# A change to a kernel

A Trainium2 kernel in raw Bass. Each change is traced through the code before it is run; then its result is given, and at the end why.

## The inputs

From the reference program:

~~~python
kernel_name = 'mk_macaron_d4_jaxref_r8_a52e1c'
~~~

The reference program's inputs, by name, type and shape:

~~~text
L0_attn_x: float32 [8, 256, 128]
L0_attn_w_qkv: float32 [128, 384]
L0_attn_w_out: float32 [128, 128]
L0_ffn_wqkv: float32 [2, 128, 1536]
L0_ffn_q_scale: float32 [2, 64]
L0_ffn_k_scale: float32 [2, 64]
L0_ffn_wo: float32 [2, 512, 128]
L0_ffn_ln_g: float32 [2, 128]
L0_ffn_ln_b: float32 [2, 128]
L0_ffn_w1: float32 [2, 128, 682]
L0_ffn_b1: float32 [2, 682]
L0_ffn_w2: float32 [2, 341, 128]
L0_ffn_b2: float32 [2, 128]
L1_attn_w_qkv: float32 [128, 384]
L1_attn_b_qkv: float32 [384]
L1_attn_w_out: float32 [128, 128]
L1_attn_b_out: float32 [128]
L1_ffn_W_fc: float32 [512, 128]
L1_ffn_W_proj: float32 [128, 512]
L2_attn_random_phases: float32 [128]
L2_attn_W_mag: float32 [128, 128]
L2_attn_b_mag: float32 [128]
L2_attn_W_q: float32 [128, 128]
L2_attn_b_q: float32 [128]
L2_attn_ln_g: float32 [512]
L2_attn_ln_b: float32 [512]
L2_attn_W1: float32 [256, 512]
L2_attn_b1: float32 [256]
L2_attn_W2: float32 [128, 256]
L2_attn_b2: float32 [128]
L2_ffn_W: float32 [128, 128]
L2_ffn_b: float32 [128]
L2_ffn_V_r: float32 [128, 32]
L2_ffn_C: float32 [128, 32]
L3_attn_gamma: float32 [128]
L3_attn_w_qkva: float32 [384, 128]
L3_ffn_ln1_g: float32 [128]
L3_ffn_ln1_b: float32 [128]
L3_ffn_ln2_g: float32 [128]
L3_ffn_ln2_b: float32 [128]
L3_ffn_mha_wq: float32 [2, 128, 16, 8]
L3_ffn_mha_bq: float32 [2, 16, 8]
L3_ffn_mha_wk: float32 [2, 128, 16, 8]
L3_ffn_mha_bk: float32 [2, 16, 8]
L3_ffn_mha_wv: float32 [2, 128, 16, 8]
L3_ffn_mha_bv: float32 [2, 16, 8]
L3_ffn_mha_wo: float32 [2, 16, 8, 128]
L3_ffn_mha_bo: float32 [2, 128]
L3_ffn_mha_rw: float32 [128, 2]
L3_ffn_mha_rb: float32 [2]
L3_ffn_ffn_rw: float32 [128, 8]
L3_ffn_ffn_rb: float32 [8]
L3_ffn_fw1: float32 [8, 128, 256]
L3_ffn_fw2: float32 [8, 256, 128]
~~~

## The kernel

This version passes the check below. Parts that the changes do not touch are left out, as marked.

~~~python
from contextlib import ExitStack
import numpy as np
import concourse.bass as bass
from concourse import mybir
F32 = mybir.dt.float32
BF16 = mybir.dt.bfloat16
U32 = mybir.dt.uint32
ALU = mybir.AluOpType
ACT = mybir.ActivationFunctionType
AXX = mybir.AxisListType.X
P = 128
BATCH, SEQ = 8, 256
# ... lines 13 to 15 left out
PER = CHUNK // SEQ
BANK = 512
BANKS = 8
MASKED = -3.0e38
DEPTH, L0_HEADS, L0_DIM, WINDOW = 2, 8, 64, 64
INNER = L0_HEADS * L0_DIM
# ... lines 22 to 24 left out
HEADS, KD = 16, P // 16
M_EXPERTS, EXPERTS, TOP_K, FF = 2, 8, 2, 2 * P
RANK = 32
def packed(parts):
    at, out = 0, {}
# ... lines 30 to 47 left out
PARTS, STACKS = 3, 4
SLOTS = ((0, 2), (1, 1), (2, 0), (0, 1), (1, 0), (0, 0))
# ... lines 50 to 64 left out
        self.sem, self.base = sem, base
# ... lines 66 to 69 left out
        self.eng, self.sem, self.n = eng, sem, 0
# ... lines 71 to 73 left out
    def wait_ge(self):
        self.eng.wait_ge(self.sem, self.n)
class Arena:
    def __init__(self, whole, columns):
        self.whole, self.columns, self.used = whole, columns, 0
    def take(self, columns, rows=P):
        at = self.used
# ... lines 81 to 83 left out
    def take_bf16(self, columns, rows=P):
        return self.take((columns + 1) // 2, rows).bitcast(BF16)
# ... lines 86 to 91 left out
class Kern:
    def __init__(self, nc, ctx, ins, out):
        self.nc, self.ctx, self.ins, self.out = nc, ctx, ins, out
        self.X = self.sbuf("residual", [P, TOKENS])
        self.X0 = self.sbuf("stream", [P, TOKENS])
# ... lines 97 to 107 left out
        self.ps = ctx.enter_context(nc.psum_tensor("ps", [P, BANKS, BANK], F32))
# ... lines 109 to 115 left out
        self.mask_q, self.mask_k = self.masks_b[:, 0:3 * P], self.masks_b[:, 3 * P:6 * P]
        self.local = self.masks_b[:, 6 * P:6 * P + SEQ]
    def sem(self, name):
        return self.ctx.enter_context(self.nc.semaphore(name))
    def sbuf(self, name, shape, dtype=F32):
        return self.ctx.enter_context(self.nc.sbuf_tensor(name, shape, dtype))
# ... lines 122 to 132 left out
    def K(self, name):
        at, n = CONST[name]
        return self.const[:, at:at + n]
    def C(self, name):
        return self.cols[:, COL[name]:COL[name] + 1]
    def wp(self, group, name):
        at, n = W[group][name]
        return self.wt[group][:, at:at + n]
    def mm(self, o, lhsT, rhs, start=True, stop=True):
        return self.nc.tensor.matmul(o, lhsT, rhs, start=start, stop=stop, skip_group_check=True)
# ... lines 143 to 146 left out
    def sig(self, name, per):
        return self.k.flag(name, per)
    def wait_ge(self, eng, flag, n):
        if n > 0:
            eng.wait_ge(flag.sem, flag.at(n))
# ... lines 152 to 162 left out
    def __init__(self, k, src, dst, eps, sq, sd, scale=None, shift=None):
        super().__init__(k, "norm")
        self.src, self.dst, self.eps, self.sq, self.sd, self.scale, self.shift = src, dst, eps, sq, sd, scale, shift
        self.centered, self.squared, self.summed = self.sig("centered", NCHUNK), self.sig("squared", NCHUNK), self.sig("summed", NCHUNK)
        self.logged, self.inverted = self.sig("logged", NCHUNK), self.sig("inverted", NCHUNK)
        self.done = self.sig("done", NCHUNK)
    def sig(self, name, per):
        return self.k.flag(f"norm_{name}", per)
    def wait_done(self, eng, c):
        self.wait_ge(eng, self.done, c + 1)
    def tensor(self, eng, src_ready=None):
        k, ps = self.k, self.k.ps
# ... lines 175 to 183 left out
        k, ps, S = self.k, self.k.ps, self.k.nc.scalar
# ... lines 185 to 195 left out
    def vector(self, eng, ch, each=None):
        k, ps, V = self.k, self.k.ps, self.k.nc.vector
# ... lines 198 to 227 left out
class L0Attend(Stage):
    GROUPS, BLOCKS, TILES = 2 * BATCH, 8, 4
    def __init__(self, k, l):
# ... lines 231 to 233 left out
        self.H = [a.take(CHUNK) for _ in range(2)]
# ... lines 235 to 245 left out
        self.mx, self.negm, self.total, self.rinv = ([a.take(8) for _ in range(2)] for _ in range(4))
        C, N, G = NCHUNK, self.BLOCKS * NCHUNK, self.GROUPS
# ... lines 248 to 253 left out
        self.valued, self.v_copied = self.sig("valued", self.TILES * C), self.sig("v_copied", self.TILES * C)
        self.scored, self.topped, self.weighed, self.o_copied = (self.sig(n, G) for n in ("scored", "topped", "weighed", "o_copied"))
        self.exped, self.inverted, self.scaled, self.turned, self.turn_copied = (
            self.sig(n, 2 * G) for n in ("exped", "inverted", "scaled", "turned", "turn_copied"))
        self.summed, self.added = self.sig("summed", BATCH), self.sig("added", BATCH)
# ... lines 259 to 270 left out
    def bank(self, G, at):
# ... lines 272 to 291 left out
        c, at = v // self.TILES, v % self.TILES * P
# ... lines 293 to 303 left out
    def score(self, eng, G):
        k, ps, mm = self.k, self.k.ps, self.k.mm
        b, g, at = G // 2, G % 2, G // 2 % PER * SEQ
# ... lines 307 to 312 left out
        for half in range(2):
            for j in range(4):
                rows = slice(32 * j, 32 * j + 32)
                mm(ps[:, j, 0:P], y[rows, 2 * g + half, at:at + P], y[rows, 4 + 2 * g + half, at:at + P], start=False, stop=half == 1)
        for half in range(2):
            for w in range(2):
                q0 = at + P + w * WINDOW
                for j in range(4):
                    rows = slice(32 * j, 32 * j + 32)
# ... lines 322 to 324 left out
    def keys(self, y, w):
# ... lines 326 to 337 left out
                o = k.nc.tensor.transpose(k.ps[:, 6, (2 * j + t) * P:(2 * j + t + 1) * P], self.prob[G % 2][:, 2 * p + j, t, :], k.K("ident"))
        o.then_inc(self.turned.sem, 1)
    def weigh(self, eng, G):
        k, mm = self.k, self.k.mm
# ... lines 342 to 345 left out
        for p in range(2):
            pt = self.probT[(2 * G + p) % 4]
# ... lines 348 to 359 left out
        k, ps = self.k, self.k.ps
# ... lines 361 to 377 left out
                    o = k.nc.tensor.transpose(ps[:, 7, x * P:(x + 1) * P], self.sums[:, x * P:(x + 1) * P], k.K("ident"))
# ... lines 379 to 399 left out
                o = k.nc.tensor.transpose(k.ps[:, 7, at:at + P], self.wide[b][:, wide:wide + P], k.K("ident"))
        o.then_inc(self.spread.sem, 1)
    def exps(self, eng, G, p):
        k, S = self.k, self.k.nc.scalar
# ... lines 404 to 408 left out
        for j in (2 * p, 2 * p + 1):
            for t in range(2):
                at = 2 * j + t
                o = S.activation(self.prob[G % 2][:, j, t, :], k.ps[:, j, t * P:(t + 1) * P], ACT.Exp, bias=self.negm[G % 2][:, at:at + 1],
                                 scale=rn[:, 2 * (b % PER) + t, 4 * g + j:4 * g + j + 1], accum_out=self.total[G % 2][:, at:at + 1])
# ... lines 414 to 426 left out
        k, ps, S = self.k, self.k.ps, self.k.nc.scalar
# ... lines 428 to 474 left out
        G, at = q // 2, q % 2 * 4
# ... lines 476 to 480 left out
        V = self.k.nc.vector
        V.memset(dv[:, :, 0:1], 0.0)
        V.tensor_copy(dv[:, :, 1:SEQ], sv[:, :, 0:SEQ - 1]).then_inc(self.high_shifted.sem, 1)
    def vector(self, eng, ch):
        k, ps, V, l = self.k, self.k.ps, self.k.nc.vector, self.l
# ... lines 486 to 494 left out
        for G in self.steps():
# ... lines 496 to 509 left out
            if c is not None:
                rows = ps[:, 7, :].rearrange("p (x m d) -> p x m d", x=4, m=4)[:, :, :, 0:4]
# ... lines 512 to 537 left out
        V, rn, s, t = self.k.nc.vector, self.rn[c % 2], self.norms2, self.trial
# ... lines 539 to 559 left out
    def scale(self, eng, q):
# ... lines 561 to 591 left out
class L0Glu(Stage):
# ... lines 593 to 602 left out
        self.down, self.added = self.sig("down", NCHUNK), self.sig("added", NCHUNK)
    def tensor(self, eng, ch):
        k, ps, mm = self.k, self.k.ps, self.k.mm
# ... lines 606 to 627 left out
    def scalar(self, eng, ch):
        k, ps, S = self.k, self.k.ps, self.k.nc.scalar
# ... lines 630 to 632 left out
        for c in range(NCHUNK):
            for j, (at, n) in enumerate(HID_BLOCKS):
# ... lines 635 to 637 left out
                S.activation(self.g[u % 2][0:n, :], ps[0:n, 2 * (u % 2) + 1, :], ACT.Gelu,
                             bias=k.C(f"L0_b1{self.l}_{3 + j}")[0:n, :]).then_inc(self.gelued.sem, 1)
    def vector(self, eng, ch):
        k, ps, V = self.k, self.k.ps, self.k.nc.vector
# ... lines 642 to 661 left out
class L0Scan(Stage):
# ... lines 663 to 670 left out
        self.keys, self.values, self.queries = (self.sig(n, NCHUNK) for n in ("keys", "values", "queries"))
        self.copied = self.sig("copied", 2 * NCHUNK)
        self.keyed, self.added = self.sig("keyed", 2 * NCHUNK), self.sig("added", NCHUNK)
        self.weighed, self.out, self.done = self.sig("weighed", 2 * NCHUNK), self.sig("out", NCHUNK), self.sig("done", NCHUNK)
    def tensor(self, eng, ch):
        k, ps, mm = self.k, self.k.ps, self.k.mm
# ... lines 677 to 708 left out
    def scalar(self, eng, ch):
        k, ps, S = self.k, self.k.ps, self.k.nc.scalar
# ... lines 711 to 714 left out
        for c in range(NCHUNK):
            self.wait_ge(eng, self.keys, c + 1)
            S.activation(self.k1[:, chunk(c)], ps[:, 0, :], ACT.Copy).then_inc(self.copied.sem, 1)
            S.activation(self.t2[:, chunk(c)], ps[:, 1, :], ACT.Copy).then_inc(self.copied.sem, 1)
    def vector(self, eng, ch):
        k, ps, V = self.k, self.k.ps, self.k.nc.vector
# ... lines 721 to 724 left out
        for n in range(NCHUNK + 1):
            c = n - 1
            if c >= 0:
                k1, t2, cum = self.k1[:, chunk(c)], self.t2[:, chunk(c)], self.cum[:, chunk(c)]
                self.wait_ge(eng, self.added, c + 1)
# ... lines 730 to 733 left out
                V.tensor_tensor(k1, cum, ps[:, 4, :], ALU.mult).then_inc(self.weighed.sem, 1)
                V.tensor_tensor(t2, cum, ps[:, 5, :], ALU.mult).then_inc(self.weighed.sem, 1)
# ... lines 736 to 741 left out
            if c >= 0:
                X = k.X[:, chunk(c)]
                self.wait_ge(eng, self.out, c + 1)
                V.tensor_tensor(X, X, ps[:, 6 + c % 2, :], ALU.add).then_inc(self.done.sem, 1)
    def gpsimd(self, eng, ch):
        G = self.k.nc.gpsimd
        for c in range(NCHUNK):
            self.wait_ge(eng, self.keyed, 2 * c + 2)
            G.tensor_tensor(self.kv[:, chunk(c)], self.k1[:, chunk(c)], self.t2[:, chunk(c)], ALU.add).then_inc(self.added.sem, 1)
class Spike(Stage):
# ... lines 752 to 760 left out
        self.down, self.copied, self.added = (self.sig(n, NCHUNK) for n in ("down", "copied", "added"))
        self.spiked, self.counted = (self.sig(n, SPIKE_STEPS * NCHUNK) for n in ("spiked", "counted"))
    def tensor(self, eng, ch):
        k, ps, mm = self.k, self.k.ps, self.k.mm
# ... lines 765 to 767 left out
        for c in range(NCHUNK):
            self.norm.wait_done(eng, max(c, 1))
            for j in range(4):
                self.wait_ge(eng, self.relued, 4 * c + j - 3)
                mm(ps[:, j, :], k.wp("L1f", "fcT")[:, j * P:(j + 1) * P], self.h[:, chunk(c)]).then_inc(self.up.sem, 1)
# ... lines 773 to 783 left out
    def count(self, eng, c):
        k = self.k
        self.norm.wait_done(eng, 3)
        self.wait_ge(eng, self.added, c - 1)
# ... lines 788 to 791 left out
        k, ps, S = self.k, self.k.ps, self.k.nc.scalar
# ... lines 793 to 804 left out
        k, V = self.k, self.k.nc.vector
# ... lines 806 to 825 left out
    def add(self, eng, c):
        k, X = self.k, self.k.X[:, chunk(c)]
        self.wait_ge(eng, self.counted, SPIKE_STEPS * (c + 1))
        k.nc.vector.scalar_tensor_tensor(X, k.ps[:, 6 + c % 2, :], 0.5 / SPIKE_STEPS, X, ALU.mult, ALU.add).then_inc(self.added.sem, 1)
class SmallHeads(Stage):
    PAIRS, QUADS, LAG = HEADS // 2, HEADS // 4, 25
    STACKS, ROWS = STACKS, KD * len(SLOTS)
    def __init__(self, k, name, group, tag, members, causal):
        super().__init__(k, name)
        a = self.arena
        self.group, self.tag, self.members, self.units, self.causal = group, tag, members, BATCH * members, causal
        self.h = a.take(TOKENS)
        self.whole = [a.take(TOKENS) for _ in range(self.STACKS)]
        self.buffer2 = self.whole[2:4]
        self.stacks = [t.bitcast(BF16).rearrange("p (x g s) -> p x g s", x=2, g=self.PAIRS) for t in self.whole]
        self.q, self.kk = [t[:, 0] for t in self.stacks], [t[:, 1] for t in self.stacks]
# ... lines 842 to 848 stand in the diff
        self.mx_parts = [a.take_bf16(2 * PARTS * HEADS).rearrange("p (x a g) -> p x a g", x=4, a=PARTS) for _ in range(2)]
        self.mx_rows = [a.take_bf16(SEQ, PARTS * HEADS) for _ in range(2)]
        self.pt = [a.take(2 * BANK).rearrange("p (h c) -> p h c", h=2) for _ in range(4)]
        self.raw = a.take(BANK)
        self.rinv = a.take(2 * HEADS).rearrange("p (a j) -> p a j", j=2)
        self.ctx = a.take(2 * P)
# ... lines 855 to 867 stand in the diff
        self.summed, self.added = self.sig("summed", BATCH), self.sig("added", BATCH)
        self.loads = 2 * len(RUNS)
        turns = [(U + self.STACKS - 1 - i) // self.STACKS for i in range(self.STACKS)]
        self.parts_out = [self.sig(f"parts_out{i}", 16 * n) for i, n in enumerate(turns)]
# ... lines 872 to 886 stand in the diff
        return self.is_unit(u) and u % self.members == self.members - 1
    def wait_out(self, eng, u):
        self.wait_ge(eng, self.added, (u + 1) // self.members)
# ... lines 890 to 973 stand in the diff
                    self.wait_ge(eng, self.v_copied, u + 1)
                    self.wait_ge(eng, self.raw_copied, u)
                c, j = x // 2, x % 2
                for t, (st, cnt, at) in enumerate(((0, SEQ, 0), (SEQ - self.n1, self.n1, SEQ))):
                    for f in range(4):
                        h = 4 * x + f
                        v = self.va[u % 3][:, t * HEADS + h, (KD + 1) * (1 - j):(KD + 1) * (3 - j)]
                        o = mm(ps[32 * f:32 * f + 2 * (KD + 1), 6, c * SEQ + st:c * SEQ + st + cnt], v,
                               self.pt[(2 * w + f // 2) % 4][:, f % 2, at:at + cnt], start=j == 0 and t == 0, stop=j == 1 and t == 1)
                o.then_inc(self.weighed.sem, 1)
# ... lines 984 to 1022 stand in the diff
                self.wait_ge(eng, self.weighed, w + 1)
                self.wait_ge(eng, self.turned, u)
                S.activation(self.raw, ps[:, 6, :], ACT.Copy).then_inc(self.raw_copied.sem, 1)
    def heads_vector(self, eng, ch):
        ps, V = self.k.ps, self.k.nc.vector
        for s, k, i in self.steps():
            if self.is_unit(k):
                self.wait_ge(eng, self.scored, s + 1)
                if i == 0:
                    self.wait_ge(eng, self.mx_split, k - 1)
                at = self.PAIRS * (i % 2) + i // 2
# ... lines 1034 to 1045 stand in the diff
                ch.wait_ge()
# ... lines 1047 to 1054 stand in the diff
        for s, k, i in self.steps():
# ... lines 1056 to 1062 stand in the diff
                mx, parts = self.mx[u % 2], self.mx_parts[u % 2]
                self.wait_ge(eng, self.topped, HEADS * (u + 1))
                self.wait_ge(eng, self.mx_turned, u - 1)
                mx = mx.rearrange("p t (e g) -> p (t e) g", e=2)
                ch.did(G.tensor_copy(parts[:, :, 0, :], mx))
                ch.wait_ge()
                ch.did(G.tensor_tensor(self.mx_rest, mx, parts[:, :, 0, :], ALU.subtract))
# ... lines 1070 to 1074 left out
            if i == 0 and self.is_unit(u):
                qk = self.qk[u % 2]
                self.wait_ge(eng, self.biased, u + 1)
                if u:
                    out = self.parts_out[(u - 1) % self.STACKS]
                    eng.wait_ge(out.sem, out.at(16 * ((u - 1) // self.STACKS + 1)))
# ... lines 1081 to 1090 left out
    def sync(self, eng):
        U = self.units
        for k in range(-2, U + 1):
            u = k - 1
            if self.is_unit(u):
                st, stacked = self.q[u % self.STACKS], self.mx_stacked[u % self.STACKS]
                self.wait_ge(eng, self.mx_copied, u + 1)
                for e in range(2):
                    row, at = 64 * e + self.ROWS, e * PARTS * self.PAIRS
                    eng.dma_start(st[row:row + PARTS], self.mx_rows[u % 2][at:at + PARTS * self.PAIRS, :]).then_inc(stacked.sem, 16)
            u = k + 2
            if self.is_unit(u):
                i, turn = u % self.STACKS, u // self.STACKS
# ... lines 1104 to 1106 left out
                    eng.wait_ge(stacked.sem, stacked.at(16 * self.loads * turn))
                eng.dma_start(scratch[0:2 * PARTS].rearrange("a p s -> p a s"), self.parts).then_inc(out.sem, 16)
                eng.wait_ge(out.sem, out.at(16 * (turn + 1)))
                if u == 2:
                    self.last_norm.wait_done(eng, 3)
# ... lines 1112 to 1118 stand in the diff
                    for e in range(2):
                        row = 64 * e + KD * slot
                        pair = rows[e, 0:2 * apart].rearrange("(x r) c -> r x c", x=2)
                        eng.dma_start(to[row:row + n], pair[0:n]).then_inc(stacked.sem, 16)
    def member(self, u):
        return slice(u % self.members * P, (u % self.members + 1) * P)
    def tokens(self, u):
        return slice(u // self.members * SEQ, (u // self.members + 1) * SEQ)
# ... lines 1127 to 1142 left out
class L1Attend(SmallHeads):
# ... lines 1144 to 1146 left out
    def tensor(self, eng, ch):
        self.norm.tensor(eng)
        if self.r == 0:
            eng.wait_ge(self.k.loaded["L1a"], 16)
# ... lines 1151 to 1159 left out
        self.heads_vector(eng, ch)
    def gpsimd(self, eng, ch):
        self.clear_values(eng, ch)
        self.heads_gpsimd(eng, ch)
    def values_scalar(self, u):
# ... lines 1165 to 1176 stand in the diff
        a = self.arena
        self.wf, self.half_b = a.take(P), a.take(1)
        self.h, self.y = a.take(TOKENS), a.take(TOKENS)
        self.norm = Norm(k, k.X, self.h, "eps5", a.take(TOKENS), a.take(TOKENS))
# ... lines 1181 to 1183 left out
        k, ps, mm = self.k, self.k.ps, self.k.mm
# ... lines 1185 to 1194 left out
    def scalar(self, eng, ch):
        k, ps, S = self.k, self.k.ps, self.k.nc.scalar
# ... lines 1197 to 1201 left out
        for c in range(NCHUNK):
            self.wait_ge(eng, self.up, c + 1)
            S.activation(self.y[:, chunk(c)], ps[:, 2 * c, :], ACT.Identity, bias=self.half_b, scale=0.5).then_inc(self.copied.sem, 1)
    def vector(self, eng, ch):
        k, V = self.k, self.k.nc.vector
# ... lines 1207 to 1216 left out
class L2Attend(Stage):
    def __init__(self, k):
# ... lines 1219 to 1228 left out
        self.wx, self.tr, self.ti, self.mr, self.mi, self.am, self.kk, self.ang, self.dev = (a.take(n) for _ in range(9))
# ... lines 1230 to 1232 left out
        N = NCHUNK
# ... lines 1234 to 1243 left out
    def tensor(self, eng, ch):
        k, ps, mm = self.k, self.k.ps, self.k.mm
# ... lines 1246 to 1248 left out
        for c in range(NCHUNK):
            self.norm.wait_done(eng, c)
            mm(ps[:, 2 * c, :], k.wp("L2", "magT"), self.h[:, chunk(c)])
            mm(ps[:, 2 * c + 1, :], k.wp("L2", "qT"), self.h[:, chunk(c)]).then_inc(self.projected.sem, 1)
# ... lines 1253 to 1257 left out
        for n in range(NCHUNK + 1):
            c = n - 1
            ctx, old = self.ctxb[n % 2], self.ctxb[c % 2]
            if c >= 0:
# ... lines 1262 to 1266 left out
                m.then_inc(self.summed.sem, 1)
# ... lines 1268 to 1281 left out
            if c >= 0:
                self.wait_ge(eng, self.gelued, 2 * c + 2)
                self.wait_ge(eng, self.added, c - 1)
# ... lines 1285 to 1290 left out
    def sines(self, eng, n, r, sin_out, cos_out):
        S = self.k.nc.scalar
# ... lines 1293 to 1296 left out
        S.activation(cos_out, cos_out, ACT.Sin, bias=self.quarter, scale=-1.0).then_inc(self.sined.sem, 1)
    def scalar(self, eng, ch):
        k, ps, S = self.k, self.k.ps, self.k.nc.scalar
        self.norm.scalar(eng)
        for c in range(NCHUNK):
            self.wait_ge(eng, self.projected, c + 1)
            S.activation(self.mag[:, chunk(c)], ps[:, 2 * c, :], ACT.Sigmoid, bias=k.C("bmag")).then_inc(self.sigmoided.sem, 1)
# ... lines 1304 to 1306 left out
        for n in range(NCHUNK + 1):
            c = n - 1
            old = self.ctxb[c % 2]
            if n < NCHUNK:
                self.wait_ge(eng, self.accumulated, n + 1)
                S.activation(self.am, self.am, ACT.Ln, bias=k.C("eps8"), scale=5.0).then_inc(self.am_logged.sem, 1)
# ... lines 1313 to 1335 left out
        V = self.k.nc.vector
# ... lines 1337 to 1348 left out
        k, V = self.k, self.k.nc.vector
# ... lines 1350 to 1356 left out
        V, mag = self.k.nc.vector, self.mag[:, chunk(n)]
# ... lines 1358 to 1363 left out
        V, x = self.k.nc.vector, self.k.X[:, chunk(c)]
        self.wait_ge(eng, self.down, c + 1)
        V.scalar_tensor_tensor(x, self.k.ps[:, 4 + 2 * (c % 2), :], self.k.C("L2_b2"), x, ALU.add, ALU.add).then_inc(self.added.sem, 1)
    def vector(self, eng, ch):
        k, ps, V = self.k, self.k.ps, self.k.nc.vector
# ... lines 1369 to 1390 left out
        for n in range(NCHUNK + 1):
            c = n - 1
            ctx, old = self.ctxb[n % 2], self.ctxb[c % 2]
# ... lines 1394 to 1431 left out
    def gpsimd(self, eng, ch):
        G = self.k.nc.gpsimd
        self.wait_ge(eng, self.sined, 1)
        for n in range(NCHUNK):
            ctx, hc = self.ctxb[n % 2], self.h[:, chunk(n)]
# ... lines 1437 to 1449 left out
class L3Scan(Stage):
    BANKS = (0, 2, 4), (6, 1, 3)
    def __init__(self, k):
# ... lines 1453 to 1458 left out
        N = NCHUNK
        (self.squared, self.summed, self.clamped, self.logged, self.rooted, self.scaled, self.projected, self.gated, self.opened, self.held) = (
            self.sig(x, N) for x in ("squared", "summed", "clamped", "logged", "rooted", "scaled", "projected", "gated", "opened", "held"))
    def tensor(self, eng, ch):
        k, ps, mm = self.k, self.k.ps, self.k.mm
# ... lines 1464 to 1474 left out
    def scalar(self, eng, ch):
        k, ps, S = self.k, self.k.ps, self.k.nc.scalar
# ... lines 1477 to 1480 left out
        for c in range(NCHUNK):
            sd = self.sd[:, chunk(c)]
            self.wait_ge(eng, self.clamped, c + 1)
            S.activation(sd, sd, ACT.Ln, bias=k.C("zero")).then_inc(self.logged.sem, 1)
            self.wait_ge(eng, self.logged, c + 1)
            S.activation(sd, sd, ACT.Exp, scale=-0.5).then_inc(self.rooted.sem, 1)
# ... lines 1487 to 1489 left out
    def vector(self, eng, ch):
        k, ps, V = self.k, self.k.ps, self.k.nc.vector
# ... lines 1492 to 1496 left out
        for c in range(NCHUNK):
            self.wait_ge(eng, self.summed, c + 1)
            V.tensor_scalar(self.sd[:, chunk(c)], ps[:, 2 * c + 1, :], float(P), 1e-24, ALU.mult, ALU.max).then_inc(self.clamped.sem, 1)
        for c in range(NCHUNK):
            h = self.h[:, chunk(c)]
            self.wait_ge(eng, self.rooted, c + 1)
            V.tensor_tensor(h, h, self.sd[:, chunk(c)], ALU.mult).then_inc(self.scaled.sem, 1)
# ... lines 1504 to 1516 left out
class Router:
    def __init__(self, stage, n, lo, e, probs, rep, mean, small):
        self.s, self.n, self.lo, self.e, self.probs, self.rep, self.mean, self.small = stage, n, lo, e, probs, rep, mean, small
        self.meaned, self.summed, self.shifted, self.exped = (stage.sig(x, 1) for x in ("route_meaned", "route_summed", "route_shifted", "route_exped"))
    def tensor(self, eng):
        s, k = self.s, self.s.k
        if s.r == 0:
            eng.wait_ge(k.loaded["L3m"], 16)
# ... lines 1525 to 1527 left out
        m.then_inc(self.summed.sem, 1)
    def scalar(self, eng):
        self.s.wait_ge(eng, self.shifted, 1)
        self.s.k.nc.scalar.activation(self.probs, self.probs, ACT.Exp).then_inc(self.exped.sem, 1)
# ... lines 1532 to 1535 left out
    def vector(self, eng, ch):
        s, k, V, e, mx = self.s, self.s.k, self.s.k.nc.vector, self.e, self.small
        v = self.probs.rearrange("p (b e) -> p b e", e=e)
        if s.r == 0:
            eng.wait_ge(k.loaded["L3m"], 16)
        ch.wait_ge()
        V.tensor_scalar(self.mean, self.mean, 1.0 / SEQ, None, ALU.mult)
        V.tensor_copy(self.rep[:, 0:e, :], k.wp("L3m", "rw")[:, self.lo:self.lo + e].unsqueeze(2).to_broadcast([P, e, P])).then_inc(self.meaned.sem, 1)
        s.wait_ge(eng, self.summed, 1)
# ... lines 1545 to 1549 left out
        V.tensor_tensor(v, v, mx.unsqueeze(2).to_broadcast([P, BATCH, e]), ALU.subtract).then_inc(self.shifted.sem, 1)
        s.wait_ge(eng, self.exped, 1)
# ... lines 1552 to 1557 left out
class L3Attend(SmallHeads):
# ... lines 1559 to 1565 left out
        mean, small, self.bop = (a.take(BATCH) for _ in range(3))
        self.bvp = a.take(M * BATCH)
# ... lines 1568 to 1572 left out
    def tensor(self, eng, ch):
# ... lines 1574 to 1576 left out
        if self.r == 0:
            eng.wait_ge(self.k.loaded["L3m"], 16)
        self.heads_tensor(eng)
    def route_tensor(self, eng):
        self.wait_ge(eng, self.biased, 1)
# ... lines 1582 to 1588 left out
    def vector(self, eng, ch):
        k, V = self.k, self.k.nc.vector
# ... lines 1591 to 1598 left out
        for m in range(M_EXPERTS):
            o = V.tensor_scalar(self.bvp.rearrange("p (b e) -> p b e", e=M_EXPERTS)[:, :, m:m + 1], mpv[:, :, m:m + 1], k.C(f"vL3_{m}"), None, ALU.mult)
# ... lines 1601 to 1603 left out
    def gpsimd(self, eng, ch):
        self.clear_values(eng, ch)
        self.heads_gpsimd(eng, ch)
    def values_scalar(self, u):
        return self.k.nc.scalar.activation(self.va[u % 3][:, :, KD + 1:2 * KD + 1], self.k.ps[:, 7, 0:2 * P].rearrange("p (n d) -> p n d", d=KD),
# ... lines 1609 to 1623 stand in the diff
        a = self.arena
        work = (a.take(TOKENS), a.take(TOKENS))
        self.n2 = a.take(TOKENS)
        self.norm = Norm(k, k.X0, self.n2, "eps6", *work, "ln2_g", "ln2_b")
        rep = work[0][:, 0:EXPERTS * P].rearrange("p (e c) -> p e c", e=EXPERTS)
        mean, self.small = (a.take(BATCH) for _ in range(2))
        self.ep = k.probs[:, 0:EXPERTS * BATCH]
        self.router = Router(self, self.n2, M_EXPERTS, EXPERTS, self.ep, rep, mean, self.small)
# ... lines 1632 to 1637 left out
        N = TOP_K * BATCH
# ... lines 1639 to 1642 left out
    def tensor(self, eng, ch):
# ... lines 1644 to 1647 left out
        N = TOP_K * BATCH
        for n in range(N + 2):
# ... lines 1650 to 1657 left out
            if u >= 0:
                b, x = u // TOP_K, u % TOP_K
                self.wait_ge(eng, self.gated, u + 1)
                self.wait_ge(eng, self.added, b - 1)
# ... lines 1662 to 1673 left out
    def vector(self, eng, ch):
        k, ps, V = self.k, self.k.ps, self.k.nc.vector
        E, N = EXPERTS, TOP_K * BATCH
# ... lines 1677 to 1710 left out
        for n in range(N + 2):
# ... lines 1712 to 1716 left out
            if u >= 0 and u % TOP_K == TOP_K - 1:
# ... lines 1718 to 1720 left out
                TT(k.X0[:, bs], k.X0[:, bs], ps[:, 4 + b % 2, 0:SEQ], ALU.add).then_inc(self.added.sem, 1)
                self.wait_ge(eng, self.added, b + 1)
                V.scalar_tensor_tensor(k.X[:, bs], k.X0[:, bs], 0.5, k.X[:, bs], ALU.mult, ALU.add)
    def gpsimd(self, eng, ch):
        G = self.k.nc.gpsimd
        self.wait_ge(eng, self.rows_ready, 1)
        for n in range(TOP_K * BATCH):
            b, x = n // TOP_K, n % TOP_K
            rows = self.row_no[:, x * BATCH + b:x * BATCH + b + 1]
            eng.indirect_dma_start(self.chosen[n], None, self.k.ins["experts"], bass.IndirectOffsetOnAxis(ap=rows, axis=0)).then_inc(self.arrived[n].sem, 16)
# ... lines 1731 to 1739 left out
def program(nc, ins, out, stages=tuple(range(12))):
    with ExitStack() as ctx:
# ... lines 1742 to 1746 left out
        with nc.Block() as block:
            @block.sync
            def _(eng):
                eng.dma_start(k.X[:], ins["x"]).then_inc(k.loaded["x"], 16)
# ... lines 1751 to 1809 left out
def constants():
# ... lines 1811 to 1815 left out
    causal = np.where(j > i, MASKED, 0.0)
# ... lines 1817 to 1821 left out
    later = np.where((key > inside + WINDOW) | (key < inside), MASKED, 0.0)
    later = np.where(i < WINDOW, np.roll(later, WINDOW, 1), later)
# ... lines 1824 to 1862 left out
def layout(a):
# ... lines 1864 to 1868 left out
    for l in range(DEPTH):
# ... lines 1870 to 1880 left out
        wo = a["L0_ffn_wo"][l].reshape(4, P, P).transpose(1, 0, 2).reshape(P, INNER)
# ... lines 1882 to 1890 left out
    weighed = np.arange(P).reshape(2, 2, 4, KD).transpose(0, 2, 1, 3).reshape(P)
# ... lines 1892 to 1947 left out
~~~

## The check

Each version is built for the chip and then run in the instruction-level simulator with its race detector on. The run must end, and the outputs must be finite and agree with the reference within bounds. A version can fail by a data race, a semaphore race, a deadlock, NaN or inf, wrong values, a read of memory that it has not written, or a refusal by the build. The simulator fills memory that was never written with NaN and refuses most reads of bytes that still belong to an earlier tile. The race detector takes semaphore waits and drains, with what follows from them, as order. Queue order serves between TensorE's matmuls and transposes, except in the row-tile case below; on another engine it does not order a compute instruction's write after an earlier compute instruction's read, whatever the distance. It also counts as data races, when nothing orders them, two engines on one PSUM bank and 32-partition quadrant, reads included; two matmuls from different row tiles of one tiling mode into one bank and quadrant; and two Pool instructions in which different Q7 cores both read or both write the same 16 partitions, the cores being counted from each operand's start partition. A wait on an engine's compute instruction covers its earlier compute instructions. Most reads of SBUF or PSUM bytes last written under another tensor's name are refused, padding included.

## Change 1, to the kernel above

~~~diff
--- before.py
+++ after.py
@@ -842,7 +842,7 @@
         self.qk = [a.take(2 * SEQ).rearrange("p (x s) -> p x s", x=2) for _ in range(2)]
         self.rest = a.take(2 * SEQ).rearrange("p (x s) -> p x s", x=2)
         self.parts = a.take_bf16(2 * PARTS * SEQ).rearrange("p (a s) -> p a s", a=2 * PARTS)
-        self.masked = a.take_bf16(2 * 3 * P).rearrange("p (e s) -> p e s", e=2)
+        self.masked = a.take_bf16(3 * 3 * P).rearrange("p (e s) -> p e s", e=3)
         self.va = [a.take(2 * HEADS * 3 * (KD + 1)).rearrange("p (n d) -> p n d", n=2 * HEADS) for _ in range(3)]
         self.mx = [a.take(2 * HEADS).rearrange("p (t h) -> p t h", t=2) for _ in range(2)]
         self.mx_rest = a.take(2 * HEADS).rearrange("p (x g) -> p x g", x=4)
@@ -855,13 +855,14 @@
         self.ctxT = [a.take(SEQ) for _ in range(2)]
         self.scale = float(1.0 / np.sqrt(np.float32(KD)))
         self.n1 = P if causal else SEQ
+        self.later = 2 if causal else 0
         U, H = self.units, HEADS
         self.cleared, self.opened = self.sig("cleared", 1), self.sig("opened", 1)
         self.projected, self.biased, self.low = (self.sig(n, U) for n in ("projected", "biased", "low"))
         self.valued, self.v_copied = self.sig("valued", U), self.sig("v_copied", U)
         self.scored, self.topped = self.sig("scored", H * U), self.sig("topped", H * U)
         self.mx_split, self.mx_turned, self.mx_copied = (self.sig(n, U) for n in ("mx_split", "mx_turned", "mx_copied"))
-        self.shifted, self.exped, self.selected = (self.sig(n, self.PAIRS * U) for n in ("shifted", "exped", "selected"))
+        self.shifted, self.exped, self.selected = self.sig("shifted", H * U), self.sig("exped", H * U), self.sig("selected", self.PAIRS * U)
         self.weighed = self.sig("weighed", self.QUADS * U)
         self.raw_copied, self.turned, self.scaled, self.turned_again, self.ctx_copied = (
             self.sig(n, U) for n in ("raw_copied", "turned", "scaled", "turned_again", "ctx_copied"))
@@ -872,15 +873,21 @@
         self.stacked = [self.sig(f"stacked{i}", 16 * self.loads * n) for i, n in enumerate(turns)]
         self.mx_stacked = [self.sig(f"mx_stacked{i}", 32 * n) for i, n in enumerate(turns)]
     def steps(self):
-        for s in range(-2 * HEADS, HEADS * (self.units + 2) + 12):
+        for s in range(-2 * HEADS - 1, HEADS * (self.units + 3) + 6 + self.later):
             yield s, s // HEADS, s % HEADS
     def pair_at(self, s):
         g = (s - self.LAG) // 2
         return g if s % 2 and 0 <= g < self.PAIRS * self.units else None
+    def other_at(self, s):
+        return (s - self.later) // HEADS, (s - self.later) % HEADS
     def quad_at(self, s):
         s -= self.LAG + (7 if self.causal else 5)
         w = s // 4
         return w if s % 4 == 0 and 0 <= w < self.QUADS * self.units else None
+    def score_bank(self, s):
+        return (0, 1, 5)[s % 3]
+    def shifted_bank(self, h):
+        return 2 + h % 3
     def is_unit(self, u):
         return 0 <= u < self.units
     def ends_batch(self, u):
@@ -890,84 +897,91 @@
     def heads_tensor(self, eng):
         k_, ps, mm, T, U = self.k, self.k.ps, self.k.mm, self.k.nc.tensor, self.units
         for s, k, i in self.steps():
-            if s == 1 - 2 * HEADS:
+            if s == 1 - 2 * HEADS + self.later:
                 self.route_tensor(eng)
-            u = k + 2
-            if i == 0 and self.is_unit(u):
+            K, I = self.other_at(s)
+            u = K + 3
+            if I == 15 and self.is_unit(u):
                 self.wait_ge(eng, self.biased, u)
-                self.wait_ge(eng, self.v_copied, k)
-                self.wait_ge(eng, self.ctx_copied, k - 3)
-                self.wait_out(eng, k - 4)
+                self.wait_ge(eng, self.v_copied, K + 1)
+                self.wait_ge(eng, self.ctx_copied, K - 2)
+                self.wait_out(eng, K - 4)
                 if u == 1:
                     self.wait_prepared(eng)
                 ms, bs = self.member(u), self.tokens(u)
                 for y, name in enumerate(("wq", "wk")):
                     o = mm(ps[:, 7, y * SEQ:(y + 1) * SEQ], k_.wp(self.group, name)[:, ms], self.h[:, bs])
                 o.then_inc(self.projected.sem, 1)
-            u = k - 1
-            if i == 3 and self.is_unit(u):
+            u = K - 4
+            if I == 3 and self.ends_batch(u):
+                self.wait_ge(eng, self.biased, min(K + 3, U))
+                self.wait_ge(eng, self.ctx_copied, u + 1)
+                self.wait_ge(eng, self.v_copied, min(K, U))
+                self.out_tensor(u // self.members)
+            u = K - 1
+            if I == 3 and self.is_unit(u):
                 self.wait_ge(eng, self.mx_split, u + 1)
-                self.wait_ge(eng, self.biased, min(k + 3, U))
-                self.wait_ge(eng, self.ctx_copied, k - 3)
-                self.wait_out(eng, k - 4)
+                self.wait_ge(eng, self.biased, min(K + 3, U))
+                self.wait_ge(eng, self.ctx_copied, K - 3)
+                self.wait_ge(eng, self.v_copied, min(K, U))
                 for t in range(2):
                     o = mm(ps[0:PARTS * HEADS, 7, t * P:(t + 1) * P], self.mx_parts[u % 2][:, 2 * t:2 * t + 2].rearrange("p e a g -> p (e a g)"), k_.ident_b[:])
                 o.then_inc(self.mx_turned.sem, 1)
-            u = k - 3
-            if i == 5 and self.is_unit(u):
+            u = K - 3
+            if I == 7 and self.is_unit(u):
                 self.wait_ge(eng, self.raw_copied, u + 1)
-                self.wait_ge(eng, self.mx_copied, min(k, U))
-                self.wait_ge(eng, self.v_copied, min(k, U))
-                self.wait_out(eng, k - 4)
+                self.wait_ge(eng, self.mx_copied, min(K, U))
+                self.wait_ge(eng, self.v_copied, min(K, U))
+                self.wait_ge(eng, self.ctx_copied, K - 3)
+                self.wait_out(eng, K - 4)
                 for t in range(2):
                     for c in range(2):
                         o = T.transpose(ps[:, 7, (2 * t + c) * P:(2 * t + c + 1) * P], self.raw[:, c * SEQ + t * P:c * SEQ + (t + 1) * P], k_.K("ident"))
                 o.then_inc(self.turned.sem, 1)
-            if i == 7 and self.is_unit(k):
-                self.wait_ge(eng, self.biased, min(k + 3, U))
-                self.wait_ge(eng, self.mx_copied, k)
-                self.wait_ge(eng, self.scaled, k - 2)
-                ms, b0 = self.member(k), k // self.members * SEQ
+            if I == 11 and self.is_unit(K):
+                self.wait_ge(eng, self.biased, min(K + 3, U))
+                self.wait_ge(eng, self.mx_copied, K)
+                self.wait_ge(eng, self.scaled, K - 2)
+                self.wait_out(eng, K - 4)
+                ms, b0 = self.member(K), K // self.members * SEQ
                 for t in range(2):
                     o = mm(ps[:, 7, t * P:(t + 1) * P], self.h[:, b0 + t * P:b0 + (t + 1) * P], k_.wp(self.group, "wv")[:, ms])
                 o.then_inc(self.valued.sem, 1)
-            if i == 9 and self.is_unit(u):
+            if I == 11 and self.is_unit(u):
                 self.wait_ge(eng, self.scaled, u + 1)
-                self.wait_ge(eng, self.v_copied, min(k + 1, U))
+                self.wait_ge(eng, self.v_copied, min(K, U))
                 for t in range(2):
-                    o = T.transpose(ps[:, 7, t * P:(t + 1) * P], self.ctx[:, t * P:(t + 1) * P], k_.K("ident"))
+                    o = T.transpose(ps[:, 7, SEQ + t * P:SEQ + (t + 1) * P], self.ctx[:, t * P:(t + 1) * P], k_.K("ident"))
                 o.then_inc(self.turned_again.sem, 1)
-            if i == 11 and self.ends_batch(u):
-                self.wait_ge(eng, self.ctx_copied, u + 1)
-                self.out_tensor(u // self.members)
             if self.is_unit(k):
                 e, q, kk = i % 2, self.q[k % self.STACKS], self.kk[k % self.STACKS]
                 rows = slice(64 * e, 64 * e + self.ROWS)
                 if i == 0:
                     stacked = self.stacked[k % self.STACKS]
                     eng.wait_ge(stacked.sem, stacked.at(16 * self.loads * (k // self.STACKS + 1)))
-                self.wait_ge(eng, self.topped, s - 1)
+                self.wait_ge(eng, self.topped, s - 2)
                 for t in range(2):
                     keys = SEQ if t else self.n1
-                    o = mm(ps[:, e, t * self.n1:t * self.n1 + keys], q[rows, i // 2, t * P:(t + 1) * P], kk[rows, i // 2, 0:keys])
+                    o = mm(ps[:, self.score_bank(s), t * self.n1:t * self.n1 + keys], q[rows, i // 2, t * P:(t + 1) * P], kk[rows, i // 2, 0:keys])
                 o.then_inc(self.scored.sem, 1)
             g = self.pair_at(s)
             if g is not None:
                 u, x = g // self.PAIRS, g % self.PAIRS
-                q, kk, bank = self.q[u % self.STACKS], self.kk[u % self.STACKS], 2 + 2 * (g % 2)
+                q, kk = self.q[u % self.STACKS], self.kk[u % self.STACKS]
                 if x == 0:
                     stacked = self.mx_stacked[u % self.STACKS]
                     eng.wait_ge(stacked.sem, stacked.at(32 * (u // self.STACKS + 1)))
-                self.wait_ge(eng, self.exped, g - 1)
+                self.wait_ge(eng, self.exped, 2 * g - 1)
                 for t, (st, cnt, at) in enumerate(((0, SEQ, 0), (SEQ - self.n1, self.n1, SEQ))):
                     for e in range(2):
                         rows = slice(64 * e, 64 * e + self.ROWS + PARTS)
-                        o = mm(ps[:, bank + e, at:at + cnt], kk[rows, x, t * P:(t + 1) * P], q[rows, x, st:st + cnt])
-                o.then_inc(self.shifted.sem, 1)
+                        o = mm(ps[:, self.shifted_bank(2 * g + e), at:at + cnt], kk[rows, x, t * P:(t + 1) * P], q[rows, x, st:st + cnt])
+                        if t:
+                            o.then_inc(self.shifted.sem, 1)
             w = self.quad_at(s)
             if w is not None:
                 u, x = w // self.QUADS, w % self.QUADS
-                self.wait_ge(eng, self.selected if self.causal else self.exped, 2 * w + 2)
+                self.wait_ge(eng, *((self.selected, 2 * w + 2) if self.causal else (self.exped, 4 * w + 4)))
                 if w == 0:
                     self.wait_ge(eng, self.opened, 1)
                 if x == 0:
@@ -984,39 +998,42 @@
     def heads_scalar(self, eng):
         k_, ps, S = self.k, self.k.ps, self.k.nc.scalar
         for s, k, i in self.steps():
-            if s == 1 - 2 * HEADS:
+            if s == 1 - 2 * HEADS + self.later:
                 self.route_scalar(eng)
-            u = k + 2
-            if i == 0 and self.is_unit(u):
+            K, I = self.other_at(s)
+            u = K + 3
+            if I == 15 and self.is_unit(u):
                 self.wait_ge(eng, self.projected, u + 1)
                 self.wait_ge(eng, self.low, u - 1)
                 for y, name in enumerate("qk"):
                     o = S.activation(self.qk[u % 2][:, y, :], ps[:, 7, y * SEQ:(y + 1) * SEQ], ACT.Identity, bias=k_.C(f"{name}{self.tag}_{u % self.members}"))
                 o.then_inc(self.biased.sem, 1)
-            u = k - 1
-            if i == 3 and self.is_unit(u):
+            u = K - 1
+            if I == 3 and self.is_unit(u):
                 self.wait_ge(eng, self.mx_turned, u + 1)
                 if u >= 2:
                     stacked = self.mx_stacked[(u - 2) % self.STACKS]
                     eng.wait_ge(stacked.sem, stacked.at(32 * ((u - 2) // self.STACKS + 1)))
                 S.activation(self.mx_rows[u % 2], ps[0:PARTS * HEADS, 7, 0:SEQ], ACT.Copy).then_inc(self.mx_copied.sem, 1)
-            if i == 7 and self.is_unit(k):
-                self.wait_ge(eng, self.valued, k + 1)
-                self.wait_ge(eng, self.weighed, self.QUADS * (k - 2))
-                if k == 0:
+            if I == 11 and self.is_unit(K):
+                self.wait_ge(eng, self.valued, K + 1)
+                self.wait_ge(eng, self.turned_again, K - 2)
+                self.wait_ge(eng, self.weighed, self.QUADS * (K - 2))
+                if K == 0:
                     self.wait_ge(eng, self.cleared, 1)
                     self.wait_prepared(eng)
-                self.values_scalar(k).then_inc(self.v_copied.sem, 1)
-            u = k - 3
-            if i == 9 and self.is_unit(u):
+                self.values_scalar(K).then_inc(self.v_copied.sem, 1)
+            u = K - 3
+            if I == 11 and self.is_unit(u):
                 self.wait_ge(eng, self.turned_again, u + 1)
                 self.context_scalar(eng, u)
             g = self.pair_at(s)
             if g is not None:
-                bank, both = 2 + 2 * (g % 2), SEQ + self.n1
-                self.wait_ge(eng, self.shifted, g + 1)
+                both = SEQ + self.n1
                 self.wait_ge(eng, self.weighed, (g - 4) // 2 + 1)
-                S.activation(self.pt[g % 4][:, :, 0:both], ps[:, bank:bank + 2, 0:both], ACT.Exp, scale=self.scale).then_inc(self.exped.sem, 1)
+                for e in range(2):
+                    self.wait_ge(eng, self.shifted, 2 * g + e + 1)
+                    S.activation(self.pt[g % 4][:, e, 0:both], ps[:, self.shifted_bank(2 * g + e), 0:both], ACT.Exp, scale=self.scale).then_inc(self.exped.sem, 1)
             w = self.quad_at(s)
             if w is not None and w % self.QUADS == self.QUADS - 1:
                 u = w // self.QUADS
@@ -1034,12 +1051,13 @@
                 mx = self.mx[k % 2][:, :, at:at + 1]
                 if self.causal:
                     for t, (st, end) in enumerate(((0, P), (P, 3 * P))):
-                        o = V.tensor_tensor_reduce(self.masked[:, i % 2, st:end], ps[:, i % 2, st:end], self.k.mask_q[:, st:end], 1.0, MASKED, ALU.add, ALU.max, mx[:, t])
+                        o = V.tensor_tensor_reduce(self.masked[:, s % 3, st:end], ps[:, self.score_bank(s), st:end], self.k.mask_q[:, st:end], 1.0, MASKED, ALU.add, ALU.max, mx[:, t])
                 else:
-                    o = V.tensor_reduce(mx, ps[:, i % 2, :].rearrange("p (t s) -> p t s", t=2), AXX, ALU.max)
+                    o = V.tensor_reduce(mx, ps[:, self.score_bank(s), :].rearrange("p (t s) -> p t s", t=2), AXX, ALU.max)
                 o.then_inc(self.topped.sem, 1)
-            u = k - 3
-            if i == 5 and self.is_unit(u):
+            K, I = self.other_at(s)
+            u = K - 3
+            if I == 7 and self.is_unit(u):
                 self.wait_ge(eng, self.turned, u + 1)
                 rows = ps[:, 7, :].rearrange("p (a d) -> p a d", d=32)[:, :, 0:2 * (KD + 1)].rearrange("p a (j d) -> p a j d", j=2)
                 ch.did(V.reciprocal(self.rinv, rows[:, :, :, KD]))
@@ -1047,8 +1065,10 @@
                 self.wait_ge(eng, self.turned_again, u)
                 V.tensor_tensor(self.ctx.rearrange("p (a j d) -> p a j d", j=2, d=KD), rows[:, :, :, 0:KD],
                                 self.rinv.unsqueeze(3).to_broadcast([P, HEADS, 2, KD]), ALU.mult).then_inc(self.scaled.sem, 1)
-            if i == 11 and self.ends_batch(u):
+            u = K - 4
+            if I == 5 and self.ends_batch(u):
                 self.wait_ge(eng, self.summed, u // self.members + 1)
+                self.wait_ge(eng, self.mx_copied, min(K, self.units))
                 self.out_vector(u // self.members)
     def heads_gpsimd(self, eng, ch):
         G, U = self.k.nc.gpsimd, self.units
@@ -1056,7 +1076,7 @@
             g = self.pair_at(s)
             if self.causal and g is not None:
                 pt = self.pt[g % 4][:, :, 0:3 * P].rearrange("p h (b c) -> p h b c", b=3)[:, :, 0:3:2]
-                self.wait_ge(eng, self.exped, g + 1)
+                self.wait_ge(eng, self.exped, 2 * g + 2)
                 G.affine_select(pt, pt, [[0, 2], [0, 2], [1, P]], ALU.is_ge, 0.0, base=0, channel_multiplier=-1).then_inc(self.selected.sem, 1)
             u = k - 1
             if i == 0 and self.is_unit(u):
@@ -1112,7 +1132,7 @@
                     self.wait_prepared(eng)
                 if u == 0 and self.r == 0:
                     eng.wait_ge(self.k.minus_stored, 16 * self.STACKS)
-                self.wait_ge(eng, self.shifted, self.PAIRS * (u - 3))
+                self.wait_ge(eng, self.shifted, HEADS * (u - 3))
                 rows = scratch.rearrange("a (r e g) s -> e (a r) (g s)", g=self.PAIRS, e=2)
                 to = self.stacks[i].rearrange("p x g s -> p x (g s)")
                 for slot, n, apart in RUNS:
@@ -1165,12 +1185,12 @@
         return self.k.nc.scalar.activation(self.va[u % 3][:, :, KD + 1:2 * KD + 1], self.k.ps[:, 7, 0:2 * P].rearrange("p (n d) -> p n d", d=KD), ACT.Copy)
     def context_scalar(self, eng, u):
         self.wait_ge(eng, self.summed, u - 1)
-        self.k.nc.scalar.activation(self.ctxT[u % 2], self.k.ps[:, 7, 0:SEQ], ACT.Identity, bias=self.k.C("vL1_0")).then_inc(self.ctx_copied.sem, 1)
+        self.k.nc.scalar.activation(self.ctxT[u % 2], self.k.ps[:, 7, SEQ:2 * SEQ], ACT.Identity, bias=self.k.C("vL1_0")).then_inc(self.ctx_copied.sem, 1)
     def out_tensor(self, b):
-        self.k.mm(self.k.ps[:, 7, 0:SEQ], self.k.wp("L1a", "wo"), self.ctxT[b % 2]).then_inc(self.summed.sem, 1)
+        self.k.mm(self.k.ps[:, 7, SEQ:2 * SEQ], self.k.wp("L1a", "wo"), self.ctxT[b % 2]).then_inc(self.summed.sem, 1)
     def out_vector(self, b):
         X = self.k.X[:, b * SEQ:(b + 1) * SEQ]
-        self.k.nc.vector.scalar_tensor_tensor(X, self.k.ps[:, 7, 0:SEQ], self.k.C("L1_bo"), X, ALU.add, ALU.add).then_inc(self.added.sem, 1)
+        self.k.nc.vector.scalar_tensor_tensor(X, self.k.ps[:, 7, SEQ:2 * SEQ], self.k.C("L1_bo"), X, ALU.add, ALU.add).then_inc(self.added.sem, 1)
 class L2Ffn(Stage):
     def __init__(self, k):
         super().__init__(k, "l2_ffn")
@@ -1609,15 +1629,15 @@
                                            ACT.Copy, scale=self.mp[:, u:u + 1])
     def context_scalar(self, eng, u):
         self.wait_ge(eng, self.summed, u // M_EXPERTS)
-        self.k.nc.scalar.activation(self.ctxT[u % M_EXPERTS], self.k.ps[:, 7, 0:SEQ], ACT.Identity, bias=self.bvp[:, u:u + 1]).then_inc(self.ctx_copied.sem, 1)
+        self.k.nc.scalar.activation(self.ctxT[u % M_EXPERTS], self.k.ps[:, 7, SEQ:2 * SEQ], ACT.Identity, bias=self.bvp[:, u:u + 1]).then_inc(self.ctx_copied.sem, 1)
     def out_tensor(self, b):
         k = self.k
         for j in range(M_EXPERTS):
-            m = k.mm(k.ps[:, 7, 0:SEQ], k.wp("L3m", "wo")[:, j * P:(j + 1) * P], self.ctxT[j], start=j == 0, stop=j == M_EXPERTS - 1)
+            m = k.mm(k.ps[:, 7, SEQ:2 * SEQ], k.wp("L3m", "wo")[:, j * P:(j + 1) * P], self.ctxT[j], start=j == 0, stop=j == M_EXPERTS - 1)
         m.then_inc(self.summed.sem, 1)
     def out_vector(self, b):
         X0 = self.k.X0[:, b * SEQ:(b + 1) * SEQ]
-        self.k.nc.vector.scalar_tensor_tensor(X0, self.k.ps[:, 7, 0:SEQ], self.bop[:, b:b + 1], X0, ALU.add, ALU.add).then_inc(self.added.sem, 1)
+        self.k.nc.vector.scalar_tensor_tensor(X0, self.k.ps[:, 7, SEQ:2 * SEQ], self.bop[:, b:b + 1], X0, ALU.add, ALU.add).then_inc(self.added.sem, 1)
 class L3Experts(Stage):
     def __init__(self, k):
         super().__init__(k, "l3_experts")
~~~

### Trace

1. Inventory of the diff, in order.
- `masked` goes from 2 slots to 3, which adds 384 bf16 values (768 bytes) per partition.
- `later` is 2 (causal) or 0. `shifted` and `exped` now count heads.
- `steps` is widened. `other_at`, `score_bank` (0, 1, 5) and `shifted_bank` (2, 3, 4) are new.
- heads_tensor moves every bank 7 job to (K, I) with new waits. Scores wait `topped, s - 2`, and pairs wait `exped, 2 * g - 1`.
- heads_scalar has the same schedule and one Exp per head. heads_vector gets the new banks and slots, and its out job moves to I=5.
- gpsimd waits `exped, 2 * g + 2`. sync waits `shifted, HEADS * (u - 3)`.
- Context and output products move to bank 7 columns 256:512.

2. Range of the loop. Projection of unit 0 needs K=-3, I=15, so s - later = -33. For later=0 this is the first step, `-2 * HEADS - 1`; for later=2 it is s=-31, inside. The last job is out_vector of unit U-1 at K=U+3, I=5, so s = 16(U+3)+5+later, exactly the last value. The last quad is at s = 32+4(4U-1) = 16U+28, also inside. Nothing is dropped.

3. Score banks. Can score s overwrite an unread bank? Score 3 goes to bank 0, last used by score 0, and waits `topped` 1. Score 17 goes to bank 5, last used by score 14, and waits 15. Three apart flips the row tile (64*e), so queue order would not suffice. The bank's last reader waited `scored`, and PE waits for that reader, so a semaphore chain orders the two matmuls. `masked[:, s % 3]` has the same spacing: `scored` s+1 implies `topped` s-2, which covers the write of s-3. Closed.

4. Pair banks. g=0 writes heads 0, 1 to banks 2, 3. g=1 writes heads 2, 3 to banks 4, 2 and waits `exped` 1, covering head 0. g=2 writes heads 4, 5 to banks 3, 4 and waits 3, covering heads 1 and 2. In general the latest former user is head 2g-2, count 2g-1. The increment sits on each head's t=1 matmul, whose completion covers the earlier t=0 one; the Trainium skill's TensorE page says matmuls complete in program order. Exp of head 2g waits 2g+1 and touches only its own bank, while head 2g+1 is in another. The four matmuls of a pair put the two row tiles in different banks. Closed.

5. Rescaled counts. A quad needs heads 4w to 4w+3: `exped` 4w+4. The select needs both heads: 2g+2. Reuse of stack u%4 needs all heads of unit u-4: 16(u-3). Reuse of `pt[g % 4]` still waits for the weigh of pair g-4. That quad is issued at LAG+7+4w, one step before pair 2w+4 at LAG+8+4w. All agree.

6. Bank 7 at I=3 for K=5, L1. Out of unit 1 waits `biased` 8 (or U), `ctx_copied` 2 and `v_copied` 5, then writes 256:512. The mx product of unit 4 follows without waiting for the out reader. Can VectorE read while PE writes? out_vector at I=5 waits `summed` 2 and also `mx_copied` 5. That count comes after mx_turned and after ScalarE's read, so neither engine is in the bank. For K above U the count is capped at U, and no later mx product exists. Closed by `self.wait_ge(eng, self.mx_copied, min(K, self.units))`.

7. I=7. The transpose of raw for unit 2 waits `mx_copied` 5, `v_copied` 5, `ctx_copied` 2 and added (5-4+1)=2. All bank 7 readers are finished. VectorE reads after `turned`.

8. I=11. The value product of unit 5 waits `scaled` 3, `mx_copied` 5 and added 2. Was the value copy of unit 4 finished? The mx product at I=3 already waited `v_copied` 5. Next, turned_again of unit 2 writes 256:512 while the value copy of unit 5 may be pending. PE does not wait for it, but ScalarE waits `turned_again` 3 = K-2 before reading, so the read comes after the transpose. `ctx_copied` then follows on ScalarE. At K=U or later there is no value product, and `v_copied` is capped at U. Closed by the added `turned_again` wait.

9. I=15. Projection of unit 8 waits `biased` 8, `v_copied` 6, `ctx_copied` 3 and added 2, which frees the whole bank. The next I=3 waits `biased` 9 and `ctx_copied` 3. When projections end, the mx job's own `v_copied` wait takes over. At K=U+3 the final out waits `ctx_copied` U, and the preceding out was read before turned of U-1 via wait_out.

10. L3, two members. Context of unit 2b+2 waits `summed` b+1. That out is issued at K=2b+5, I=3, and the context is at K=2b+5, I=11. `ctxT` is free and the wait is satisfiable. Odd outs are absent, yet mx still waits `ctx_copied`.

11. Is there a cycle? Vector's wait for `mx_copied` K needs PE's mx, `mx_split` K, then `topped` 16K, issued by vector before step 16K. Gpsimd before that has earlier selects, splits and `low` jobs. Weigh of unit u waits `raw_copied` u, issued at s=16u+28 causal, before 16u+32. Raw copy of u waits `turned` u, emitted by PE at 16u+41, before ScalarE's 16u+44. Non-causal gives 16u+39 against 16u+42. Sync's parts for u need heads through unit u-4, finished near 16(u-2)+7, ahead of scores at 16u. `biased` of u needs `low` of u-2, issued earlier. No cycle appears.

12. Bank 5 is now touched at s=2, much earlier than pair 0. Could the norm or an older stage still read it? Before any score PE has issued projection 1, behind `self.wait_prepared(eng)`, and waited `stacked`. The body of wait_prepared is left out. Later projections read all chunks of `h` with no other norm wait of PE printed, so it or another left-out line carries that order. Route work also precedes it.

13. Space: 192 more fp32 columns in an arena whose size is left out; the growth is small. `masked` is only written. The new Exp operands are PSUM reads and SBUF fp32 writes, legal for ScalarE. Readers of 256:512 all moved together with the writers in both attention classes.

14. Weighing: no printed line leaves a fault. The riskiest new access is turned_again beside the pending value copy in bank 7, closed by ScalarE's `self.wait_ge(eng, self.turned_again, K - 2)`; the early out of bank 7 is closed by `mx_copied`. Residual doubt lies in the unseen wait_prepared and arena size. The forecast is that it passes.

Verdict before the run: it passes the check (chance of passing: 86 in 100).

### Result

The version passed the check. It also gave the right result on a Trainium2 chip.

## Why change 1 passed

A near version failed with a data race:

~~~text
PsumBankConflict: PSUM bank conflict (core 0): PE WRITE(ps) and the earlier Activation READ(ps) both use PSUM bank 7, partitions 0-31, and nothing orders them: the earlier instruction is Activation instruction #1693 and engine PE is only synchronized with Activation instructions through #1692.
Prior Instruction I-17211 : ACT Activation wait:S[summed]>=51 out=[dt.float32@arena_set+21056:[[29440, 128], [1, 256]]] in=[dt.float32@ps_set+3840:[[4096, 128], [1, 256]], dt.float32@arena_set+21606:[[29440, 128], [1, 1]], 1, 0] func=ActivationFunctionType.Identity  update:S[ctx_copied]++1
[cut]
~~~

From that version to this one:

~~~diff
--- before.py
+++ after.py
@@ -933,4 +933,5 @@
                 self.wait_ge(eng, self.mx_copied, min(K, U))
                 self.wait_ge(eng, self.v_copied, min(K, U))
+                self.wait_ge(eng, self.ctx_copied, K - 3)
                 self.wait_out(eng, K - 4)
                 for t in range(2):
~~~

The easiest place to break is the raw transposes at `I == 7`, which write PSUM bank 7 while ScalarE may still be reading a context product there. The case is decided by `self.wait_ge(eng, self.ctx_copied, K - 3)`, the one line that the near version lacks.

Through K=U the line is redundant, because the mx product at `I == 3` waits the same count. With two members (U=16), K=18 has no mx product, since `is_unit(17)` is false. It also has no output product, since unit 14 does not end a batch. Of the waits on ScalarE that are left at `I == 7` (`raw_copied`, `mx_copied` and `v_copied`, each 16), `raw_copied` 16 reaches furthest.

Without causal masking, that raw copy is issued at step 282 and the context copy of unit 14 at 283. With causal masking the steps are 284 and 285. The message matches: PE is synchronized through #1692, and the Identity read is #1693. Its input offset is 3840 = 7*512+256. The unit and K are likely, as the message names neither.

`ctx_copied` 15 covers that copy. The conflict rule is in the message and on the Trainium skill's PSUM page: two engines may not be on one bank and quadrant together, even in different columns.

The trace in hindsight. The forecast was right. Step 7 lists the deciding wait, but only at K=5, where the mx product's `ctx_copied` wait already covers it. The drain at K=18 was never run.

Step 10 is false: "yet mx still waits `ctx_copied`" fails at K=18, where no mx product exists and the `I == 7` wait alone protects the bank. Its "Odd outs are absent" is false too: `ends_batch` holds for the odd units, so the outs of the even units are the absent ones.

Step 9 is false: for "Projection of unit 8" it gives "added 2". Unit 8 exists only with U=16 and two members, so `wait_out` of unit 1 asks for (1+1)//2 = 1.

Step 12 rests on `wait_prepared` or another left-out line, and step 13 on an arena size not shown. The pass settles for the build and the simulator that some order holds and that the arena is large enough, and the chip's result was also right.

To carry over. When jobs sharing a PSUM bank are rescheduled in a software pipeline, recheck each write at the last trips, where neighbouring jobs and the waits they carried no longer exist, for every member count.
